# A change to a kernel

A Trainium2 kernel in Tile. Each change is traced through the code before it is run; then its result is given, and at the end why.

## The inputs

From the reference program:

~~~python
kernel_name = 'mk_macaron_d1_jaxref_r8_b4f904'
~~~

The reference program's inputs, by name, type and shape:

~~~text
L0_attn_u: float32 [8, 512, 128]
L0_attn_WA: float32 [128, 128]
L0_attn_WB: float32 [128, 128]
L0_attn_WAf: float32 [128, 128]
L0_attn_WBf: float32 [128, 128]
L0_attn_w1: float32 [1, 128]
L0_attn_w2: float32 [1, 128]
L0_attn_b: float32 [1]
L0_attn_Wc: float32 [1, 128]
L0_ffn_centroids: float32 [64, 128]
L0_ffn_expert_biases: float32 [64]
L0_ffn_Ws_up: float32 [128, 64]
L0_ffn_Ws_down: float32 [64, 128]
L0_ffn_W_up: float32 [64, 128, 64]
L0_ffn_W_down: float32 [64, 64, 128]
~~~

## The kernel

This version passes the check below.

~~~python
from collections import deque
from contextlib import ExitStack
import concourse.bass as bass
import concourse.tile as tile
from concourse import mybir
from concourse.bass_types import dram_disjoint_views
from concourse.masks import make_identity
from concourse._compat import with_exitstack
F32 = mybir.dt.float32
I32 = mybir.dt.int32
AF = mybir.ActivationFunctionType
ALU = mybir.AluOpType
AX = mybir.AxisListType
P = 128
EPS_LN = 1e-5
EPS_W = 1e-8
LOWEST = -3.4028234663852886e38
GROUP = 2
SCALE_LAG = 9
DOWN_LAG = 11
CW_BUFS = 3
FIRST = 8
SHARED = (16, 24)
HID_BUFS = DOWN_LAG + 2
CHUNKS = [(0, (5, 6, 7))]
DENSE = [(0, s) for s in range(5)] + [(1, s) for s in range(8)]
LATER_X = (5, 6, 7, 2, 3, 4)
QUAD = 4
UNIT_LAG = 4
UNIT_PERIOD = 3
POOL_RATE = 1.25
BACK_BUFS = 7
ADD_LAG = 4
@with_exitstack
def macaron_kernel(
    ctx: ExitStack,
    tc: tile.TileContext,
    x: bass.AP,
    wb: bass.AP,
    wbf: bass.AP,
    w1: bass.AP,
    w2: bass.AP,
    b: bass.AP,
    centroids: bass.AP,
    expert_biases: bass.AP,
    ws_up: bass.AP,
    ws_down: bass.AP,
    w_up: bass.AP,
    w_down: bass.AP,
    out: bass.AP,
):
    nc = tc.nc
    B, T, D = x.shape
    E, _, F = w_up.shape
    NT = T // P
    NP = E // 2
    NG = NP // GROUP
    D1 = D + 1
    K = 8
    DU = F + D
    H = T // 2
    NH = NT // 2
    assert D == P and 2 * F == P and E == F and NT == 4 and NP % GROUP == 0
    const = ctx.enter_context(tc.tile_pool(name="const", bufs=1))
    resid = ctx.enter_context(tc.tile_pool(name="resid", bufs=1))
    norm = ctx.enter_context(tc.tile_pool(name="norm", bufs=2))
    route = ctx.enter_context(tc.tile_pool(name="route", bufs=2))
    small = ctx.enter_context(tc.tile_pool(name="small", bufs=4))
    cwp = ctx.enter_context(tc.tile_pool(name="cwp", bufs=CW_BUFS))
    hid = ctx.enter_context(tc.tile_pool(name="hid", bufs=HID_BUFS))
    unit = ctx.enter_context(tc.tile_pool(name="unit", bufs=2))
    chunk = ctx.enter_context(tc.tile_pool(name="chunk", bufs=1))
    back = ctx.enter_context(tc.tile_pool(name="back", bufs=BACK_BUFS))
    dram = ctx.enter_context(tc.tile_pool(name="dram", bufs=2, space=bass.MemoryType.DRAM))
    ps_up = ctx.enter_context(tc.tile_pool(name="ps_up", bufs=2, space=bass.MemoryType.PSUM))
    ps_y = ctx.enter_context(tc.tile_pool(name="ps_y", bufs=2, space=bass.MemoryType.PSUM))
    ps_m = ctx.enter_context(tc.tile_pool(name="ps_m", bufs=1, space=bass.MemoryType.PSUM))
    ps_un = ctx.enter_context(tc.tile_pool(name="ps_un", bufs=2, space=bass.MemoryType.PSUM))
    ctx.enter_context(tc.manual_schedule())
    xs = [
        resid.tile([P, NT, D], F32, tag=f"x{s}", name=f"x{s}") for s in range(B)
    ]
    ident = const.tile([P, P], F32, name="ident")
    make_identity(nc, ident)
    minus_half = const.tile([P, NT], F32, name="minus_half")
    nc.gpsimd.memset(minus_half, -0.5)
    warm = const.tile([P, 1], F32, name="warm")
    nc.scalar.activation(warm, ident[:, 0:1], AF.Silu)
    def load_x(s, a=0, e=NT):
        src = x[s].rearrange("(n p) d -> p n d", p=P)
        nc.sync.dma_start(out=xs[s][:, a:e, :], in_=src[:, a:e, :])
    wup = const.tile([P, E, F], F32, name="wup")
    wtwice = const.tile([P, E, D], F32, name="wtwice")
    wdn = const.tile([P, NP, D], F32, name="wdn")
    wsl = const.tile([P, 2, 2, F], F32, name="wsl")
    wsdn = const.tile([P, D], F32, name="wsdn")
    cent = const.tile([E, D], F32, name="cent")
    bias_bc = const.tile([P, E], F32, name="bias_bc")
    wb_sb = const.tile([D, D], F32, name="wb_sb")
    wbf_sb = const.tile([D, D], F32, name="wbf_sb")
    w12 = const.tile([P, 2, D], F32, name="w12")
    w12c = const.tile([D, 2], F32, name="w12c")
    b_bc = const.tile([P, 1], F32, name="b_bc")
    def load_up(e0, e1):
        nc.sync.dma_start(
            out=wup[:, e0:e1, :], in_=w_up[e0:e1].rearrange("e d f -> d e f")
        )
    def load_twice(e0, e1):
        for k in range(2):
            nc.sync.dma_start(
                out=wtwice[k * F : (k + 1) * F, e0:e1, :],
                in_=w_down[e0:e1].rearrange("e f d -> f e d"),
            )
    def load_down(e0, e1):
        nc.sync.dma_start(
            out=wdn[:, e0 // 2 : e1 // 2, :],
            in_=w_down[e0:e1].rearrange("(q two) f d -> (two f) q d", two=2),
        )
    load_x(0, 0, NH)
    load_x(0, NH, NT)
    nc.sync.dma_start(out=cent, in_=centroids)
    for k in range(2):
        nc.sync.dma_start(out=wsl[:, k, k, :], in_=ws_up)
    load_up(0, E // 8)
    nc.sync.dma_start(out=bias_bc, in_=expert_biases.partition_broadcast(P))
    load_up(E // 8, E // 4)
    load_up(E // 4, E // 2)
    load_up(E // 2, E)
    load_x(1)
    load_down(0, E // 4)
    load_down(E // 4, E // 2)
    def load_rest():
        for k in range(2):
            nc.sync.dma_start(out=wsdn[k * F : (k + 1) * F, :], in_=ws_down)
        load_down(E // 2, E)
        for s in LATER_X:
            load_x(s)
        nc.sync.dma_start(out=wb_sb, in_=wb)
        nc.sync.dma_start(out=wbf_sb, in_=wbf)
        nc.sync.dma_start(out=w12[:, 0, :], in_=w1[0].partition_broadcast(P))
        nc.sync.dma_start(out=w12[:, 1, :], in_=w2[0].partition_broadcast(P))
        with nc.allow_non_contiguous_dma(reason="two columns, once"):
            nc.sync.dma_start(out=w12c[:, 0:1], in_=w1.rearrange("o d -> d o"))
            nc.sync.dma_start(out=w12c[:, 1:2], in_=w2.rearrange("o d -> d o"))
        nc.sync.dma_start(out=b_bc, in_=b.partition_broadcast(P))
        for e in range(0, E, E // 4):
            load_twice(e, e + E // 4)
    def transposed(dst, src, rows):
        ps = ps_un.tile([P, 512], F32, tag="un", name="turn_ps")
        nc.tensor.transpose(ps[:, :rows], src, ident[:rows, :rows])
        nc.scalar.copy(dst, ps[:, :rows])
    turn_ps = ps_un.tile([P, 512], F32, tag="un", name="cent_ps")
    nc.tensor.transpose(turn_ps[:, :E], cent, ident[:E, :E])
    for k in range(2):
        nc.scalar.copy(wsl[:, k, 1 - k, :], turn_ps[:, :E])
    mix_b = const.tile([P, D1], F32, name="mix_b")
    mix_bf = const.tile([P, D1], F32, name="mix_bf")
    half_b = const.tile([P, 1], F32, name="half_b")
    def make_mix():
        for k, (dst, src) in enumerate(((mix_b, wb_sb), (mix_bf, wbf_sb))):
            transposed(dst[:, :D], src, D)
            ps = ps_un.tile([P, 512], F32, tag="un", name="gate_ps")
            nc.tensor.matmul(
                ps[:, 0:1], lhsT=src, rhs=w12c[:, k : k + 1], start=True, stop=True
            )
            nc.scalar.copy(dst[:, D:D1], ps[:, 0:1])
            yield
        nc.scalar.mul(half_b, b_bc, 0.5)
    G4 = max(len(seqs) for _, seqs in CHUNKS) * NT
    UNITS = G4 * P * K // P + E
    ones = const.tile([P, P], F32, name="ones")
    nc.gpsimd.memset(ones, 1.0)
    below = const.tile([P, P], F32, name="below")
    nc.gpsimd.memset(below, 0.0)
    nc.gpsimd.affine_select(
        out=below,
        in_=below,
        compare_op=ALU.is_ge,
        fill=1.0,
        base=0,
        pattern=[[-1, P]],
        channel_multiplier=1,
    )
    upto = const.tile([E, E], F32, name="upto")
    nc.gpsimd.tensor_tensor(upto, below[:E, :E], ident[:E, :E], ALU.add)
    count = const.tile([E, UNITS], F32, name="count")
    nc.gpsimd.iota(
        count,
        pattern=[[1, UNITS]],
        base=0,
        channel_multiplier=0,
        allow_small_or_imprecise_dtypes=True,
    )
    first_row = const.tile([E, UNITS], F32, name="first_row")
    nc.gpsimd.tensor_scalar(first_row, count, float(P), None, ALU.mult)
    zeros = const.tile([P, D], F32, name="zeros")
    nc.gpsimd.memset(zeros, 0.0)
    def stats(src, name, parts=1):
        st = small.tile([P, NT, nc.vector.BN_STATS_DIM], F32, tag="st", name=f"st_{name}")
        mv = small.tile([P, NT, nc.vector.BN_AGGR_DIM], F32, tag="mv", name=f"mv_{name}")
        rstd = small.tile([P, NT], F32, tag="rstd", name=f"rstd_{name}")
        for part in range(parts):
            js = range(part * NT // parts, (part + 1) * NT // parts)
            for j in js:
                nc.vector.bn_stats(st[:, j, :], src[:, j, :])
            for j in js:
                nc.vector.bn_aggr(mv[:, j, :], st[:, j, :])
            at = slice(js[0], js[-1] + 1)
            nc.gpsimd.tensor_scalar(rstd[:, at], mv[:, at, 1], EPS_LN, None, ALU.add)
            nc.gpsimd.tensor_tensor(rstd[:, at], rstd[:, at], minus_half[:, at], ALU.pow)
        return mv, rstd
    def normed(src, mv, rstd, name, keep):
        pool, tag = (norm, "u") if keep is None else (chunk, f"su{keep}")
        u = pool.tile([P, NT, D1], F32, tag=tag, name=f"u_{name}")
        for j in range(NT):
            nc.vector.tensor_scalar(
                u[:, j, :D],
                src[:, j, :],
                mv[:, j, 0:1],
                rstd[:, j : j + 1],
                ALU.subtract,
                ALU.mult,
            )
        return u
    def turned(dst, src, name, parts=1):
        for part in range(parts):
            js = range(part * NT // parts, (part + 1) * NT // parts)
            ps = ps_un.tile([P, len(js) * P], F32, tag="un", name=f"ps_{name}_{part}")
            for n, j in enumerate(js):
                nc.tensor.transpose(ps[:, n * P : (n + 1) * P], src[:, j, :D], ident)
            dst(js[0] * P, (js[-1] + 1) * P, ps)
    def mix(s, stream, keep):
        xt = xs[s]
        mv, rstd = stats(xt, f"mix{s}")
        yield
        u = normed(xt, mv, rstd, f"mix{s}", keep)
        for k, j in ((0, 0), (1, NT - 1)):
            ew = norm.tile([P, D], F32, tag="ew", name=f"ew{s}_{k}", bufs=1)
            nc.vector.tensor_tensor(ew, u[:, j, :D], w12[:, k, :], ALU.mult)
            nc.vector.tensor_reduce(u[:, j, D:D1], ew, AX.X, ALU.add)
        yield
        yield
        ut = norm.tile([P, T + 1], F32, tag=f"mix{stream}", name=f"mixt{s}", bufs=1)
        nc.gpsimd.memset(ut[:, 0:1], 0.0)
        nc.gpsimd.memset(ut[:, T : T + 1], 0.0)
        turned(lambda a, e, ps: nc.scalar.copy(ut[:, 1:T], ps[:, 1:T]), u, f"mixt{s}")
        yield
        yield
        for half in range(NT // 2):
            pfb = ps_m.tile([P, 2, D1], F32, tag=stream, name=f"pfb{s}_{half}")
            for k in range(2):
                j = 2 * half + k
                nc.tensor.matmul(
                    pfb[:, k, :],
                    lhsT=ut[:, j * P : (j + 1) * P],
                    rhs=mix_b,
                    start=True,
                    stop=False,
                )
                nc.tensor.matmul(
                    pfb[:, k, :],
                    lhsT=ut[:, j * P + 1 : (j + 1) * P + 1],
                    rhs=mix_bf,
                    start=False,
                    stop=True,
                )
            k, j, at = ((0, 0, 0), (1, NT - 1, P - 1))[half]
            nc.vector.scalar_tensor_tensor(
                pfb[:, k, :], u[:, j, :], ident[:, at : at + 1], pfb[:, k, :], ALU.mult, ALU.add
            )
            gam = small.tile([P, 2], F32, tag="gam", name=f"gam{s}_{half}")
            nc.scalar.activation(gam, pfb[:, :, D], AF.Tanh, bias=half_b, scale=0.5)
            yield
            sg = small.tile([P, 2], F32, tag="sg", name=f"sg{s}_{half}")
            nc.vector.tensor_scalar(sg, gam, 0.5, 0.5, ALU.mult, ALU.add)
            rest = small.tile([P, 2], F32, tag="rest", name=f"rest{s}_{half}")
            nc.vector.tensor_scalar(rest, gam, -0.5, 0.5, ALU.mult, ALU.add)
            for k in range(2):
                j = 2 * half + k
                nc.vector.scalar_tensor_tensor(
                    xt[:, j, :], pfb[:, k, :D], sg[:, k : k + 1], xt[:, j, :], ALU.mult, ALU.add
                )
                nc.vector.scalar_tensor_tensor(
                    xt[:, j, :], u[:, j, :D], rest[:, k : k + 1], xt[:, j, :], ALU.mult, ALU.add
                )
            yield
    items = DENSE
    uts = {}
    shared = {}
    cw_ts = {}
    cw_tiles = {}
    finished = set()
    def load_cw(g):
        i, q = divmod(g, NG)
        t = cwp.tile([P, GROUP, T], F32, tag="cw", name=f"cw{g}")
        rows = cw_ts[i][2 * GROUP * q : 2 * GROUP * (q + 1), :].rearrange(
            "(g two) t -> two g t", two=2
        )
        for e in range(2):
            nc.sync.dma_start(
                out=t[e * F : (e + 1) * F, :, :], in_=rows[e].partition_broadcast(F)
            )
        cw_tiles[g] = t
    class Item:
        pass
    def front(it, layer, s, name, parts=1, keep=None):
        if layer == 1:
            yield from mix(s, "a" if keep is None else "b", keep)
        mv, rstd = stats(xs[s], f"f{name}", parts)
        yield
        u = normed(xs[s], mv, rstd, f"f{name}", keep)
        it.u = u
        yield
        yield
        tag, bufs = ("ut", 2) if keep is None else ("mixb", 1)
        utt = norm.tile([P, T + 1], F32, tag=tag, name=f"ut{name}", bufs=bufs)
        ut = utt[:, :T]
        turned(lambda a, e, ps: nc.scalar.copy(ut[:, a:e], ps), u, f"ft{name}", parts)
        it.ut = ut
        yield
        sl = ps_un.tile([P, 2, H], F32, tag="un", name=f"sl{name}")
        tag, bufs = ("hsh", 4) if keep is None else ("hshb", 1)
        hsh = small.tile([P, H], F32, tag=tag, name=f"hsh{name}", bufs=bufs)
        lg = route.tile([P, H], F32, tag="lg", name=f"lg{name}")
        for k in range(2):
            nc.tensor.matmul(
                sl[:, k, :],
                lhsT=wsl[:, k, :, :].rearrange("d a f -> d (a f)"),
                rhs=ut[:, k * H : (k + 1) * H],
                start=True,
                stop=True,
            )
        for k in range(2):
            at, other = slice(k * F, (k + 1) * F), slice((1 - k) * F, (2 - k) * F)
            nc.vector.tensor_copy(lg[other, :], sl[other, k, :])
            nc.scalar.activation(hsh[at, :], sl[at, k, :], AF.Silu)
        it.hsh = hsh
        it.lg = lg
        yield
    def routing(it, name, half, stream, chosen=None):
        pa = ps_m.tile([P, NT, E], F32, tag=stream, name=f"pa{name}")
        for j in range(NH):
            nc.tensor.transpose(
                pa[:, 2 * j : 2 * j + 2, :].rearrange("p c e -> p (c e)"),
                it.lg[:, j * P : (j + 1) * P],
                ident,
            )
        yield
        biased = route.tile([P, NT, E], F32, tag="biased", name=f"biased{name}")
        nc.vector.tensor_tensor(
            biased, pa, bias_bc.unsqueeze(1).to_broadcast([P, NT, E]), ALU.add
        )
        sig = route.tile([P, NT, E], F32, tag="rsig", name=f"rsig{name}")
        nc.scalar.activation(sig, pa, AF.Sigmoid)
        top = route.tile([P, NT, 8], F32, tag="top", name=f"top{name}")
        left = route.tile([P, NT, E], F32, tag="left", name=f"left{name}")
        for j in range(NT):
            nc.vector.max(top[:, j, :], biased[:, j, :])
        yield
        for j in range(NT):
            nc.vector.match_replace(left[:, j, :], top[:, j, :], biased[:, j, :], LOWEST)
        yield
        if chosen is None:
            chosen = left
        if it.cw is None:
            it.cw = route.tile([P, NT, E], F32, tag="cw", name=f"cwtok{name}")
        cw = it.cw
        nc.vector.tensor_tensor(chosen, left, biased, ALU.not_equal)
        nc.vector.tensor_tensor(cw, sig, chosen, ALU.mult)
        yield
        tot = small.tile([P, NT], F32, tag="tot", name=f"tot{name}")
        nc.vector.tensor_reduce(tot, cw, AX.X, ALU.add)
        nc.vector.tensor_scalar(tot, tot, EPS_W, None, ALU.add)
        inv = small.tile([P, NT], F32, tag="inv", name=f"inv{name}")
        nc.vector.reciprocal(inv, tot)
        if half != 1.0:
            nc.vector.tensor_scalar(inv, inv, half, None, ALU.mult)
        nc.vector.tensor_tensor(
            cw, cw, inv.unsqueeze(2).to_broadcast([P, NT, E]), ALU.mult
        )
        yield
    def prep(i):
        layer, s = items[i]
        it = Item()
        it.cw = None
        for _ in front(it, layer, s, i, 2 if i == 0 else 1):
            yield
        uts[i] = it.ut
        shared[i] = it.hsh
        yield from routing(it, i, 1.0, "a")
        yield
        pc = ps_un.tile([P, H], F32, tag="un", name=f"pc{i}")
        for j in range(NH):
            nc.tensor.transpose(
                pc[:, j * P : (j + 1) * P],
                it.cw[:, 2 * j : 2 * j + 2, :].rearrange("p c e -> p (c e)"),
                ident,
            )
        cw_sb = route.tile([P, H], F32, tag="cw_sb", name=f"cw_sb{i}", bufs=1)
        nc.scalar.copy(cw_sb, pc)
        cw_t = dram.tile([E, T], F32, tag="cw_t", name=f"cw_t{i}")
        nc.sync.dma_start(out=cw_t[:, H:], in_=cw_sb[:E, :])
        nc.sync.dma_start(out=cw_t[:, :H], in_=cw_sb[E:, :])
        cw_ts[i] = cw_t
    def done(layer, s, at=slice(0, NT)):
        finished.add((layer, s))
        if layer == 1:
            dst = out[s].rearrange("(n p) d -> p n d", p=P)
            nc.sync.dma_start(out=dst[:, at, :], in_=xs[s][:, at, :])
    def finish(i, yt):
        layer, s = items[i]
        parts = 2 if i == len(items) - 1 else 1
        for part in range(parts):
            js = range(part * NT // parts, (part + 1) * NT // parts)
            po = ps_un.tile([P, len(js), D], F32, tag="un", name=f"po{i}_{part}")
            for n, j in enumerate(js):
                nc.tensor.transpose(po[:, n, :], yt[:, j * P : (j + 1) * P], ident)
            at = slice(js[0], js[-1] + 1)
            nc.vector.tensor_tensor(xs[s][:, at, :], po, xs[s][:, at, :], ALU.add)
            done(layer, s, at)
    class Chunk:
        pass
    pool_work = deque()
    coming_units = deque()
    def token_tile(r):
        j, c = divmod(r, 2)
        return j + (2 if c == 0 else 0)
    def sorted_chunk(n):
        layer, seqs = CHUNKS[n]
        while not all(layer == 0 or (0, s) in finished for s in seqs):
            yield
        ch = Chunk()
        g4 = len(seqs) * NT
        ch.units = g4 * K + E
        ch.rows = g4 * P * K
        ch.seqs, ch.layer, ch.n = seqs, layer, n
        xsort = nc.dram_tensor(f"xsort{n}", (ch.rows + P, D), F32, kind="Internal").ap()
        ch.xsort = xsort
        nc.sync.dma_start(out=xsort[ch.rows :, :], in_=zeros)
        ch.ysort = nc.dram_tensor(f"ysort{n}", (ch.units * P, D), F32, kind="Internal").ap()
        chosen = chunk.tile([P, G4, E], F32, tag="chosen", name=f"chosen{n}")
        weight = chunk.tile([P, G4, E], F32, tag="weight", name=f"weight{n}")
        sofar = chunk.tile([P, G4 + 1, E], F32, tag="sofar", name=f"sofar{n}")
        us = []
        nc.vector.tensor_scalar(sofar[:, 0, :], ones[:, :E], 0.0, None, ALU.mult)
        for q, s in enumerate(seqs):
            it = Item()
            it.cw = weight[:, q * NT : (q + 1) * NT, :]
            name = f"s{n}_{q}"
            for _ in front(it, layer, s, name, keep=q):
                yield
            us.append(it.u)
            for k in range(2):
                rows = slice(k * F, (k + 1) * F)
                ps = ps_un.tile([P, NH, D], F32, tag="un", name=f"sh{name}_{k}")
                for j in range(NH):
                    nc.tensor.matmul(
                        ps[:, j, :],
                        lhsT=it.hsh[rows, j * P : (j + 1) * P],
                        rhs=wsdn[rows, :],
                        start=True,
                        stop=True,
                    )
                at = slice(k * NH, (k + 1) * NH)
                nc.vector.scalar_tensor_tensor(
                    xs[s][:, at, :], ps, 0.5, xs[s][:, at, :], ALU.mult, ALU.add
                )
            yield
            yield from routing(it, name, 0.5, "b", chosen[:, q * NT : (q + 1) * NT, :])
            for r in range(q * NT, (q + 1) * NT):
                nc.vector.tensor_tensor(
                    sofar[:, r + 1, :], sofar[:, r, :], chosen[:, r, :], ALU.add
                )
            yield
        cps = ps_un.tile([P, 512], F32, tag="un", name=f"cps{n}")
        nc.tensor.matmul(cps[:E, :P], lhsT=sofar[:, g4, :], rhs=ones, start=True, stop=True)
        crep = chunk.tile([E, P], F32, tag="crep", name=f"crep{n}")
        nc.scalar.copy(crep, cps[:E, :P])
        yield
        over = chunk.tile([E, G4], F32, tag="over", name=f"over{n}")
        nc.vector.tensor_scalar(over[:, :g4], first_row[:, :g4], crep[:, 0:1], None, ALU.is_lt)
        num = chunk.tile([E, 1], F32, tag="num", name=f"num{n}")
        nc.vector.tensor_reduce(num, over[:, :g4], AX.X, ALU.add)
        nrep = chunk.tile([E, P], F32, tag="nrep", name=f"nrep{n}")
        nc.vector.tensor_scalar(nrep, ones[:E, :], num, float(P), ALU.mult, ALU.mult)
        short = chunk.tile([E, 1], F32, tag="short", name=f"short{n}")
        nc.vector.tensor_tensor(short, crep[:, 0:1], nrep[:, 0:1], ALU.subtract)
        yield
        eps = ps_un.tile([P, 512], F32, tag="un", name=f"eps{n}")
        nc.tensor.matmul(eps[:E, 0:1], lhsT=upto, rhs=num, start=True, stop=True)
        end = chunk.tile([E, 1], F32, tag="end", name=f"end{n}")
        nc.vector.tensor_copy(end, eps[:E, 0:1])
        behind = chunk.tile([E, UNITS], F32, tag="behind", name=f"behind{n}")
        nc.vector.tensor_scalar(
            behind[:, : ch.units], count[:, : ch.units], end, None, ALU.is_ge
        )
        yield
        ups = ps_un.tile([P, 2, 256], F32, tag="un", name=f"ups{n}")
        for k, lhsT in enumerate((short, ones[:E, 0:1])):
            nc.tensor.matmul(
                ups[0:1, k, : ch.units],
                lhsT=lhsT,
                rhs=behind[:, : ch.units],
                start=True,
                stop=True,
            )
        rowf = chunk.tile([1, UNITS], F32, tag="rowf", name=f"rowf{n}")
        nc.vector.tensor_tensor(
            rowf[:, : ch.units], ups[0:1, 0, : ch.units], first_row[0:1, : ch.units], ALU.add
        )
        ch.row = chunk.tile([1, UNITS], I32, tag="row", name=f"row{n}")
        nc.vector.tensor_scalar(
            ch.row[:, : ch.units], rowf[:, : ch.units], float(ch.rows), None, ALU.min
        )
        ch.expert = chunk.tile([1, UNITS], I32, tag="expert", name=f"expert{n}")
        nc.vector.tensor_scalar(
            ch.expert[:, : ch.units], ups[0:1, 1, : ch.units], float(E - 1), None, ALU.min
        )
        yield
        ch.place = []
        views = dram_disjoint_views(xsort, g4 * K)
        strict = below[:E, :E].unsqueeze(1).to_broadcast([E, NT, E])
        for q, s in enumerate(seqs):
            at = slice(q * NT, (q + 1) * NT)
            pos = ps_m.tile([P, 2, NT, E], F32, tag="b", name=f"pos{n}_{q}")
            for k, lhsT in enumerate((crep, nrep)):
                nc.tensor.matmul(
                    pos[:, k, :, :], lhsT=below, rhs=chosen[:, at, :], start=True, stop=False
                )
                nc.tensor.matmul(
                    pos[:, k, :, :], lhsT=ones, rhs=sofar[:, at, :], start=False, stop=False
                )
                nc.tensor.matmul(pos[:, k, :, :], lhsT=lhsT, rhs=strict, start=False, stop=True)
            yield
            key = chunk.tile([P, 2, NT, E], F32, tag="key", name=f"key{n}_{q}")
            for k in range(2):
                nc.vector.scalar_tensor_tensor(
                    key[:, k, :, :], pos[:, k, :, :], 1.0, chosen[:, at, :], ALU.add, ALU.mult
                )
            yield
            best = chunk.tile([P, 2, NT, K], F32, tag="best", name=f"best{n}_{q}")
            for k in range(2):
                for r in range(NT):
                    nc.vector.max(best[:, k, r, :], key[:, k, r, :])
                yield
            place = chunk.tile([P, 2, NT, K], I32, tag=f"place{q}", name=f"place{n}_{q}")
            nc.vector.tensor_scalar(place, best, -1.0, None, ALU.add)
            share = chunk.tile([P, NT, K], F32, tag=f"share{q}", name=f"share{n}_{q}")
            for r in range(NT):
                for k in range(K):
                    junk = small.tile([P, E], F32, tag="junk", name="junk", bufs=2)
                    nc.vector.scalar_tensor_tensor(
                        junk,
                        key[:, 0, r, :],
                        best[:, 0, r, k : k + 1],
                        weight[:, q * NT + r, :],
                        ALU.is_equal,
                        ALU.mult,
                        accum_out=share[:, r, k : k + 1],
                    )
                    if k % 4 == 3:
                        yield
            ch.place.append((place, share))
            for r in range(NT):
                for k in range(K):
                    pool_work.append(
                        lambda u=us[q], place=place, r=r, k=k, v=views[
                            (q * NT + r) * K + k
                        ]: nc.gpsimd.indirect_dma_start(
                            out=v,
                            out_offset=bass.IndirectOffsetOnAxis(
                                ap=place[:, 0, r, k : k + 1], axis=0
                            ),
                            in_=u[:, token_tile(r), :D],
                            in_offset=None,
                        )
                    )
        pool_work.append(lambda: coming_units.append(ch))
    def load_unit(ch, g):
        un = Item()
        un.ch, un.g = ch, g
        at = slice(QUAD * g, QUAD * (g + 1))
        _, rows = nc.values_load_multi_w_load_instructions(
            ch.row[0:1, at],
            engines=[mybir.EngineType.SP],
            min_val=0,
            max_val=ch.rows,
            skip_runtime_bounds_check_because="the rows are at most the last one here",
        )
        un.x = unit.tile([P, QUAD, D], F32, tag="ux", name=f"ux{ch.n}_{g}", bufs=3)
        for k in range(QUAD):
            nc.sync.dma_start(out=un.x[:, k, :], in_=ch.xsort[bass.ds(rows[k], P), :])
        return un
    def take(un, ks):
        if ks[0] == 0:
            at = slice(QUAD * un.g, QUAD * (un.g + 1))
            _, un.experts = nc.values_load_multi_w_load_instructions(
                un.ch.expert[0:1, at],
                engines=[mybir.EngineType.Activation],
                min_val=0,
                max_val=E - 1,
                skip_runtime_bounds_check_because="the experts are at most the last one here",
            )
            un.w = unit.tile([P, QUAD, DU], F32, tag="uw", name=f"uw{un.ch.n}_{un.g}")
        for k in ks:
            e = bass.ds(un.experts[k], 1)
            at = slice(k % 2 * F, (k % 2 + 1) * F)
            nc.scalar.copy(un.w[:, k, :F], wup[:, e, :].rearrange("p a f -> p (a f)"))
            nc.scalar.copy(un.w[at, k, F:], wtwice[at, e, :].rearrange("p a f -> p (a f)"))
    def turn_unit(un):
        ps = ps_un.tile([P, QUAD, P], F32, tag="un", name="unx")
        for k in range(QUAD):
            nc.tensor.transpose(ps[:, k, :], un.x[:, k, :], ident)
        un.xt = unit.tile([P, QUAD, P], F32, tag="uxt", name=f"uxt{un.ch.n}_{un.g}")
        nc.scalar.copy(un.xt, ps)
    def up_unit(un):
        ps = ps_un.tile([P, QUAD // 2, P], F32, tag="un", name="unh")
        for k in range(QUAD):
            q, half = divmod(k, 2)
            nc.tensor.matmul(
                ps[half * F : (half + 1) * F, q, :],
                lhsT=un.w[:, k, :F],
                rhs=un.xt[:, k, :],
                start=True,
                stop=True,
            )
        un.h = unit.tile([P, QUAD // 2, P], F32, tag="uh", name=f"uh{un.ch.n}_{un.g}")
        nc.scalar.activation(un.h, ps, AF.Silu)
    def down_unit(un):
        two = [ps_un.tile([P, QUAD // 2, D], F32, tag="un", name="uny") for _ in range(2)]
        for k in range(QUAD):
            q, half = divmod(k, 2)
            rows = slice(half * F, (half + 1) * F)
            nc.tensor.matmul(
                two[half][:, q, :],
                lhsT=un.h[rows, q, :],
                rhs=un.w[rows, k, F:],
                start=True,
                stop=True,
            )
        un.y = unit.tile([P, QUAD // 2, 2, D], F32, tag="uy", name=f"uy{un.ch.n}_{un.g}")
        nc.scalar.copy(un.y[:, :, 0, :], two[0])
        nc.vector.tensor_copy(un.y[:, :, 1, :], two[1])
    def store_unit(un):
        dst = un.ch.ysort.rearrange("(u p) d -> p u d", p=P)
        nc.sync.dma_start(
            out=dst[:, QUAD * un.g : QUAD * (un.g + 1), :],
            in_=un.y.rearrange("p q a d -> p (q a) d"),
        )
        un.ch.stored += 1
        if un.ch.stored == un.ch.units // QUAD:
            combine(un.ch)
    sums = deque()
    def combine(ch):
        for q, s in enumerate(ch.seqs):
            place, share = ch.place[q]
            for r in range(NT):
                for k in range(K):
                    pool_work.append(
                        lambda s=s, r=r, k=k, place=place, share=share: gather(
                            ch, s, r, k, place, share
                        )
                    )
    def gather(ch, s, r, k, place, share):
        t = back.tile([P, D], F32, tag="back", name="back")
        nc.gpsimd.indirect_dma_start(
            out=t,
            out_offset=None,
            in_=ch.ysort,
            in_offset=bass.IndirectOffsetOnAxis(ap=place[:, 1, r, k : k + 1], axis=0),
        )
        def add():
            j = token_tile(r)
            nc.vector.scalar_tensor_tensor(
                xs[s][:, j, :], t, share[:, r, k : k + 1], xs[s][:, j, :], ALU.mult, ALU.add
            )
            if k == K - 1 and r == NT - 1:
                done(ch.layer, s)
        sums.append((step + ADD_LAG, add))
    hs = {}
    ys = {}
    later = {}
    def up(n):
        i, pair = divmod(n, NP)
        ph = ps_up.tile([P, T], F32, tag="ph", name=f"ph{n}")
        w = wup[:, 2 * pair : 2 * pair + 2, :].rearrange("d e f -> d (e f)")
        nc.tensor.matmul(ph, lhsT=w, rhs=uts[i], start=True, stop=True)
        h = hid.tile([P, T], F32, tag="h", name=f"h{n}")
        nc.scalar.activation(h, ph, AF.Silu)
        hs[n] = h
    def scale(n):
        group, g = divmod(n, GROUP)
        h = hs[n]
        nc.vector.tensor_tensor(h, h, cw_tiles[group][:, g, :], ALU.mult)
        if g == GROUP - 1:
            cw_tiles.pop(group)
            if group + CW_BUFS < len(items) * NG:
                load_cw(group + CW_BUFS)
    def down(n):
        i, pair = divmod(n, NP)
        if pair == 0 and i not in ys:
            ys[i] = ps_y.tile([P, T], F32, tag="y", name=f"y{i}")
        nc.tensor.matmul(
            ys[i],
            lhsT=wdn[:, pair, :],
            rhs=hs.pop(n),
            start=pair == 0 and i % 2 == 0,
            stop=pair == NP - 1,
        )
        if i % 2 == 0 and pair in SHARED:
            last = i + 1 == len(items)
            if not last and i + 1 not in ys:
                ys[i + 1] = ps_y.tile([P, T], F32, tag="y", name=f"y{i + 1}")
            k = SHARED.index(pair)
            for at, item in sorted([(k, i)] + ([] if last else [(1 - k, i + 1)])):
                rows = slice(at * F, (at + 1) * F)
                nc.tensor.matmul(
                    ys[item][:, at * H : (at + 1) * H],
                    lhsT=wsdn[rows, :],
                    rhs=shared[item][rows, :],
                    start=item > i and k == 0,
                    stop=False,
                )
        if pair == NP - 1:
            yt = norm.tile([P, T], F32, tag="yt", name=f"yt{i}", bufs=1)
            y = ys.pop(i)
            if i == len(items) - 1:
                nc.scalar.mul(yt[:, :H], y[:, :H], 0.5)
                nc.vector.tensor_scalar(yt[:, H:], y[:, H:], 0.5, None, ALU.mult)
            else:
                nc.scalar.mul(yt, y, 0.5)
            later[n + 2] = lambda: finish(i, yt)
    total = len(items) * NP
    def beside():
        for n in range(len(CHUNKS)):
            yield from sorted_chunk(n)
    def unit_stages(un):
        return [
            (UNIT_LAG, lambda: take(un, range(0, 2))),
            (UNIT_LAG, lambda: turn_unit(un)),
            (UNIT_LAG + 1, lambda: take(un, range(2, QUAD))),
            (UNIT_LAG + 1, lambda: up_unit(un)),
            (UNIT_LAG + 2, lambda: down_unit(un)),
            (UNIT_LAG + 3, lambda: store_unit(un)),
        ]
    step = 0
    running = []
    credit = 0.0
    next_unit = 0
    current = None
    def background():
        nonlocal credit, next_unit, current
        if prepping[0] is not None and next(prepping[0], prepping) is prepping:
            prepping[0] = None
        while sums and sums[0][0] <= step:
            sums.popleft()[1]()
        running.sort(key=lambda x: (x[0], x[1]))
        while running and running[0][0] <= step:
            running.pop(0)[2]()
        if current is None and coming_units:
            current = coming_units.popleft()
            current.g = current.stored = 0
            next_unit = step + 1
        if current is not None and step >= next_unit:
            un = load_unit(current, current.g)
            for at, what in unit_stages(un):
                running.append((step + at, len(running) + 100 * step, what))
            current.g += 1
            if current.g == current.units // QUAD:
                current = None
            next_unit = step + UNIT_PERIOD
        credit = min(credit + POOL_RATE, 4.0)
        while pool_work and credit >= 1.0:
            pool_work.popleft()()
            credit -= 1.0
    prepping = [None]
    coming = prep(0)
    while 0 not in shared:
        next(coming)
    mixing = make_mix()
    n = -1
    for n in range(total + DOWN_LAG):
        step = n
        i, pair = divmod(n, NP)
        if n < total:
            if pair == 0 and i > 0:
                for _ in coming or ():
                    pass
            if i > 0 and pair == 1 or i == 0 and pair == FIRST:
                for _ in coming or ():
                    pass
                if i == 0:
                    for g in range(CW_BUFS):
                        load_cw(g)
                    load_rest()
                    prepping[0] = beside()
                coming = prep(i + 1) if i + 1 < len(items) else None
                if i + 1 < len(items):
                    layer, s = items[i + 1]
                    while layer == 1 and (0, s) not in finished:
                        step += 1
                        background()
            up(n)
        if 0 <= n - SCALE_LAG < total:
            scale(n - SCALE_LAG)
        if n >= DOWN_LAG:
            down(n - DOWN_LAG)
        if n - DOWN_LAG in later:
            later.pop(n - DOWN_LAG)()
        if coming is not None and n < total:
            next(coming, None)
        if i == 1 and n < total:
            next(mixing, None)
        background()
    for k in sorted(later):
        later[k]()
    while prepping[0] or pool_work or running or current or coming_units or sums:
        step += 1
        background()
_INS = [
    "L0_attn_u",
    "L0_attn_WB",
    "L0_attn_WBf",
    "L0_attn_w1",
    "L0_attn_w2",
    "L0_attn_b",
    "L0_ffn_centroids",
    "L0_ffn_expert_biases",
    "L0_ffn_Ws_up",
    "L0_ffn_Ws_down",
    "L0_ffn_W_up",
    "L0_ffn_W_down",
]
_OUTS = [((8, 512, 128), "float32")]
def kernel(**inputs):
    import numpy as _np
    import concourse.bacc as _bacc
    import concourse.tile as _tile
    from concourse import mybir as _mybir
    from concourse.bass_utils import run_bass_kernel_spmd as _run
    nc = _bacc.Bacc("TRN2", target_bir_lowering=False, num_devices=1)
    arrays, args = {}, []
    for name in _INS:
        a = _np.ascontiguousarray(inputs[name])
        arrays[f"in_{name}_dram"] = a
        args.append(nc.dram_tensor(f"in_{name}_dram", a.shape, _mybir.dt.from_np(a.dtype), kind="ExternalInput").ap())
    for i, (shape, dtype) in enumerate(_OUTS):
        dt = _mybir.dt.from_np(_np.dtype(dtype))
        args.append(nc.dram_tensor(f"out_{i}_dram", shape, dt, kind="ExternalOutput").ap())
    with _tile.TileContext(nc) as tc:
        macaron_kernel(tc, *args)
    r = _run(nc, [arrays], core_ids=[0])
    return r.results[0]["out_0_dram"]
~~~

## The check

Each version is built for the chip and then run in the instruction-level simulator with its race detector on. The run must end, and the outputs must be finite and agree with the reference within bounds. A version can fail by a data race, a semaphore race, a deadlock, NaN or inf, wrong values, a read of memory that it has not written, or a refusal by the build. The simulator fills memory that was never written with NaN and refuses most reads of bytes that still belong to an earlier tile. Tile gives a tile its slot at its first write; tiles of one tag take their slots in the order in which the code first writes them, while other ready work may be reordered; a deadlock over slots is found when the kernel is built.

## Change 1, to the kernel above

~~~diff
--- before.py
+++ after.py
@@ -16,20 +16,21 @@
 EPS_W = 1e-8
 LOWEST = -3.4028234663852886e38
 GROUP = 2
-SCALE_LAG = 9
-DOWN_LAG = 11
-CW_BUFS = 3
-FIRST = 8
+SCALE_LAG = 12
+DOWN_LAG = 14
+CW_BUFS = 6
+FIRST = 11
 SHARED = (16, 24)
 HID_BUFS = DOWN_LAG + 2
 CHUNKS = [(0, (5, 6, 7))]
 DENSE = [(0, s) for s in range(5)] + [(1, s) for s in range(8)]
-LATER_X = (5, 6, 7, 2, 3, 4)
+LATER_X = (5, 2, 6, 7, 3, 4)
+CHUNK_DELAY = 6
 QUAD = 4
 UNIT_LAG = 4
 UNIT_PERIOD = 3
 POOL_RATE = 1.25
-BACK_BUFS = 7
+BACK_BUFS = 6
 ADD_LAG = 4
 @with_exitstack
 def macaron_kernel(
@@ -57,7 +58,6 @@
     NG = NP // GROUP
     D1 = D + 1
     K = 8
-    DU = F + D
     H = T // 2
     NH = NT // 2
     assert D == P and 2 * F == P and E == F and NT == 4 and NP % GROUP == 0
@@ -90,8 +90,7 @@
         src = x[s].rearrange("(n p) d -> p n d", p=P)
         nc.sync.dma_start(out=xs[s][:, a:e, :], in_=src[:, a:e, :])
     wup = const.tile([P, E, F], F32, name="wup")
-    wtwice = const.tile([P, E, D], F32, name="wtwice")
-    wdn = const.tile([P, NP, D], F32, name="wdn")
+    wdn = const.tile([P, E, D], F32, name="wdn")
     wsl = const.tile([P, 2, 2, F], F32, name="wsl")
     wsdn = const.tile([P, D], F32, name="wsdn")
     cent = const.tile([E, D], F32, name="cent")
@@ -105,17 +104,13 @@
         nc.sync.dma_start(
             out=wup[:, e0:e1, :], in_=w_up[e0:e1].rearrange("e d f -> d e f")
         )
-    def load_twice(e0, e1):
+    def load_down(e0, e1, odd):
+        dst = wdn.rearrange("f (q two) d -> two f q d", two=2)[odd]
+        src = w_down[e0:e1].rearrange("(q two) f d -> two f q d", two=2)
         for k in range(2):
             nc.sync.dma_start(
-                out=wtwice[k * F : (k + 1) * F, e0:e1, :],
-                in_=w_down[e0:e1].rearrange("e f d -> f e d"),
-            )
-    def load_down(e0, e1):
-        nc.sync.dma_start(
-            out=wdn[:, e0 // 2 : e1 // 2, :],
-            in_=w_down[e0:e1].rearrange("(q two) f d -> (two f) q d", two=2),
-        )
+                out=dst[k * F : (k + 1) * F, e0 // 2 : e1 // 2, :], in_=src[k ^ odd]
+            )
     load_x(0, 0, NH)
     load_x(0, NH, NT)
     nc.sync.dma_start(out=cent, in_=centroids)
@@ -127,14 +122,17 @@
     load_up(E // 4, E // 2)
     load_up(E // 2, E)
     load_x(1)
-    load_down(0, E // 4)
-    load_down(E // 4, E // 2)
+    load_down(0, E // 2, 0)
     def load_rest():
         for k in range(2):
             nc.sync.dma_start(out=wsdn[k * F : (k + 1) * F, :], in_=ws_down)
-        load_down(E // 2, E)
-        for s in LATER_X:
+        yield
+        load_down(E // 2, E, 0)
+        yield
+        yield
+        for s in LATER_X[:2]:
             load_x(s)
+            yield
         nc.sync.dma_start(out=wb_sb, in_=wb)
         nc.sync.dma_start(out=wbf_sb, in_=wbf)
         nc.sync.dma_start(out=w12[:, 0, :], in_=w1[0].partition_broadcast(P))
@@ -143,8 +141,15 @@
             nc.sync.dma_start(out=w12c[:, 0:1], in_=w1.rearrange("o d -> d o"))
             nc.sync.dma_start(out=w12c[:, 1:2], in_=w2.rearrange("o d -> d o"))
         nc.sync.dma_start(out=b_bc, in_=b.partition_broadcast(P))
-        for e in range(0, E, E // 4):
-            load_twice(e, e + E // 4)
+        yield
+        for s in LATER_X[2:]:
+            load_x(s)
+            yield
+            yield
+        for e in range(0, E, E // 8):
+            load_down(e, e + E // 8, 1)
+            yield
+            yield
     def transposed(dst, src, rows):
         ps = ps_un.tile([P, 512], F32, tag="un", name="turn_ps")
         nc.tensor.transpose(ps[:, :rows], src, ident[:rows, :rows])
@@ -293,12 +298,11 @@
     def load_cw(g):
         i, q = divmod(g, NG)
         t = cwp.tile([P, GROUP, T], F32, tag="cw", name=f"cw{g}")
-        rows = cw_ts[i][2 * GROUP * q : 2 * GROUP * (q + 1), :].rearrange(
-            "(g two) t -> two g t", two=2
-        )
+        rows = cw_ts[i][:, GROUP * q : GROUP * (q + 1), :]
         for e in range(2):
             nc.sync.dma_start(
-                out=t[e * F : (e + 1) * F, :, :], in_=rows[e].partition_broadcast(F)
+                out=t[e * F : (e + 1) * F, :, :].rearrange("p g t -> p (g t)"),
+                in_=rows[e].rearrange("g t -> (g t)").partition_broadcast(F),
             )
         cw_tiles[g] = t
     class Item:
@@ -398,9 +402,12 @@
             )
         cw_sb = route.tile([P, H], F32, tag="cw_sb", name=f"cw_sb{i}", bufs=1)
         nc.scalar.copy(cw_sb, pc)
-        cw_t = dram.tile([E, T], F32, tag="cw_t", name=f"cw_t{i}")
-        nc.sync.dma_start(out=cw_t[:, H:], in_=cw_sb[:E, :])
-        nc.sync.dma_start(out=cw_t[:, :H], in_=cw_sb[E:, :])
+        cw_t = dram.tile([2, NP, T], F32, tag="cw_t", name=f"cw_t{i}")
+        for k in range(2):
+            nc.sync.dma_start(
+                out=cw_t[:, :, (1 - k) * H : (2 - k) * H].rearrange("two q t -> q two t"),
+                in_=cw_sb[k * E : (k + 1) * E, :],
+            )
         cw_ts[i] = cw_t
     def done(layer, s, at=slice(0, NT)):
         finished.add((layer, s))
@@ -425,8 +432,14 @@
     def token_tile(r):
         j, c = divmod(r, 2)
         return j + (2 if c == 0 else 0)
+    def at_rows(column):
+        rows = small.tile([P, 1], I32, tag="rows", name="rows", bufs=8)
+        nc.vector.tensor_copy(rows, column)
+        return bass.IndirectOffsetOnAxis(ap=rows, axis=0)
     def sorted_chunk(n):
         layer, seqs = CHUNKS[n]
+        for _ in range(CHUNK_DELAY if n == 0 else 0):
+            yield
         while not all(layer == 0 or (0, s) in finished for s in seqs):
             yield
         ch = Chunk()
@@ -512,9 +525,17 @@
         nc.vector.tensor_scalar(
             ch.row[:, : ch.units], rowf[:, : ch.units], float(ch.rows), None, ALU.min
         )
-        ch.expert = chunk.tile([1, UNITS], I32, tag="expert", name=f"expert{n}")
+        quads = ch.units // QUAD
+        ch.expert = chunk.tile([1, UNITS // QUAD, QUAD + 2], I32, tag="expert", name=f"expert{n}")
         nc.vector.tensor_scalar(
-            ch.expert[:, : ch.units], ups[0:1, 1, : ch.units], float(E - 1), None, ALU.min
+            ch.expert[:, :quads, :QUAD],
+            ups[0:1, 1, : ch.units].rearrange("o (q k) -> o q k", k=QUAD),
+            float(E - 1),
+            None,
+            ALU.min,
+        )
+        nc.vector.tensor_scalar(
+            ch.expert[:, :quads, QUAD:], ch.expert[:, :quads, 1:QUAD:2], 1, None, ALU.bitwise_xor
         )
         yield
         ch.place = []
@@ -568,9 +589,7 @@
                             (q * NT + r) * K + k
                         ]: nc.gpsimd.indirect_dma_start(
                             out=v,
-                            out_offset=bass.IndirectOffsetOnAxis(
-                                ap=place[:, 0, r, k : k + 1], axis=0
-                            ),
+                            out_offset=at_rows(place[:, 0, r, k : k + 1]),
                             in_=u[:, token_tile(r), :D],
                             in_offset=None,
                         )
@@ -593,20 +612,22 @@
         return un
     def take(un, ks):
         if ks[0] == 0:
-            at = slice(QUAD * un.g, QUAD * (un.g + 1))
             _, un.experts = nc.values_load_multi_w_load_instructions(
-                un.ch.expert[0:1, at],
+                un.ch.expert[0:1, un.g, :],
                 engines=[mybir.EngineType.Activation],
                 min_val=0,
                 max_val=E - 1,
                 skip_runtime_bounds_check_because="the experts are at most the last one here",
             )
-            un.w = unit.tile([P, QUAD, DU], F32, tag="uw", name=f"uw{un.ch.n}_{un.g}")
+            un.wu = unit.tile([P, QUAD, F], F32, tag="uwu", name=f"uwu{un.ch.n}_{un.g}")
+            un.wd = unit.tile([P, QUAD // 2, D], F32, tag="uwd", name=f"uwd{un.ch.n}_{un.g}")
         for k in ks:
+            q, half = divmod(k, 2)
+            at = slice(half * F, (half + 1) * F)
             e = bass.ds(un.experts[k], 1)
-            at = slice(k % 2 * F, (k % 2 + 1) * F)
-            nc.scalar.copy(un.w[:, k, :F], wup[:, e, :].rearrange("p a f -> p (a f)"))
-            nc.scalar.copy(un.w[at, k, F:], wtwice[at, e, :].rearrange("p a f -> p (a f)"))
+            nc.scalar.copy(un.wu[:, k, :], wup[:, e, :].rearrange("p a f -> p (a f)"))
+            e = bass.ds(un.experts[QUAD + q if half else k], 1)
+            nc.scalar.copy(un.wd[at, q, :], wdn[at, e, :].rearrange("p a f -> p (a f)"))
     def turn_unit(un):
         ps = ps_un.tile([P, QUAD, P], F32, tag="un", name="unx")
         for k in range(QUAD):
@@ -619,7 +640,7 @@
             q, half = divmod(k, 2)
             nc.tensor.matmul(
                 ps[half * F : (half + 1) * F, q, :],
-                lhsT=un.w[:, k, :F],
+                lhsT=un.wu[:, k, :],
                 rhs=un.xt[:, k, :],
                 start=True,
                 stop=True,
@@ -634,7 +655,7 @@
             nc.tensor.matmul(
                 two[half][:, q, :],
                 lhsT=un.h[rows, q, :],
-                rhs=un.w[rows, k, F:],
+                rhs=un.wd[rows, q, :],
                 start=True,
                 stop=True,
             )
@@ -667,7 +688,7 @@
             out=t,
             out_offset=None,
             in_=ch.ysort,
-            in_offset=bass.IndirectOffsetOnAxis(ap=place[:, 1, r, k : k + 1], axis=0),
+            in_offset=at_rows(place[:, 1, r, k : k + 1]),
         )
         def add():
             j = token_tile(r)
@@ -702,7 +723,7 @@
             ys[i] = ps_y.tile([P, T], F32, tag="y", name=f"y{i}")
         nc.tensor.matmul(
             ys[i],
-            lhsT=wdn[:, pair, :],
+            lhsT=wdn[:, 2 * pair, :],
             rhs=hs.pop(n),
             start=pair == 0 and i % 2 == 0,
             stop=pair == NP - 1,
@@ -750,8 +771,9 @@
     current = None
     def background():
         nonlocal credit, next_unit, current
-        if prepping[0] is not None and next(prepping[0], prepping) is prepping:
-            prepping[0] = None
+        for run in (loading, prepping):
+            if run[0] is not None and next(run[0], run) is run:
+                run[0] = None
         while sums and sums[0][0] <= step:
             sums.popleft()[1]()
         running.sort(key=lambda x: (x[0], x[1]))
@@ -760,7 +782,7 @@
         if current is None and coming_units:
             current = coming_units.popleft()
             current.g = current.stored = 0
-            next_unit = step + 1
+            next_unit = step + 3
         if current is not None and step >= next_unit:
             un = load_unit(current, current.g)
             for at, what in unit_stages(un):
@@ -774,6 +796,7 @@
             pool_work.popleft()()
             credit -= 1.0
     prepping = [None]
+    loading = [None]
     coming = prep(0)
     while 0 not in shared:
         next(coming)
@@ -792,7 +815,7 @@
                 if i == 0:
                     for g in range(CW_BUFS):
                         load_cw(g)
-                    load_rest()
+                    loading[0] = load_rest()
                     prepping[0] = beside()
                 coming = prep(i + 1) if i + 1 < len(items) else None
                 if i + 1 < len(items):
~~~

### Trace

1. Hunks in order.
- Constants: lags 12/14, `CW_BUFS` 6, `FIRST` 11, `HID_BUFS` becomes 16, `LATER_X` reordered, `CHUNK_DELAY` 6, `BACK_BUFS` 6.
- `DU` and `wtwice` go; `wdn` grows to [P, E, D].
- `load_down` takes `odd`; `load_rest` becomes a generator.
- `load_cw` and `cw_t` use a [2, NP, T] DRAM layout.
- `at_rows` adds tag `rows`, 8 slots, for both indirect DMAs.
- `ch.expert` becomes [1, 40, 6] with an xor column pair.
- `take`, `up_unit`, `down_unit` use `wu` and `wd`.
- `down` reads `wdn[:, 2 * pair, :]`.
- `background` steps `loading`; first unit starts at `step + 3`.

2. Sizes: E=64, F=64, NP=32, NG=16, T=512, G4=12, UNITS=12*8+64=160. SBUF changes in bytes, small tiles padded to 32: hid +6144, cwp +12288, wtwice -32768, wdn +16384, unit weights 6144 to 4096 (-2048), back -512, rows +256, expert +320. Net is +64. The total must be formed, since the margin is unknown.

3. Full sum:
- const 58336
- resid 16384
- norm 15040 (u 4160, ew 512, mixa 2080, mixb 2080, ut 4160, yt 2048)
- route 11520
- small 7168
- cwp 24576
- hid 32768
- unit 20480
- chunk 23232
- back 3072

The sum is 212576. The Trainium skill's SBUF page gives about 208 KiB usable, 224 less 16, which is 212992. That leaves a few hundred bytes. A seventh `back` slot would have given 213088, so the cut to 6 is what makes it fit. PSUM pools are untouched.

4. Does `wdn` hold the right experts? `dst = ...[odd]` selects slots 2q+odd. Half k receives `src[k ^ odd]`, expert 2q+(k^odd). Even slot: half 0 is 2q and half 1 is 2q+1, the old pair layout, so `wdn[:, 2 * pair, :]` is unchanged in content. Odd slot: half 0 is 2q+1 and half 1 is 2q. In general half 0 of slot e is expert e, half 1 is expert e^1. For odd k, `take` reads half 1 at `un.experts[QUAD + q]`, which is e^1, and so gets expert e. The extra columns come from `1:QUAD:2`, k=1 and 3, matching q=0 and 1.

5. Is the xor legal? `ch.expert[:, :quads, 1:QUAD:2], 1, None, ALU.bitwise_xor` is int32 in and out on VectorE. The Trainium skill's DVE operand page says bit-vector mode passes raw bits and takes the immediate as a raw 32-bit pattern; the code passes the integer 1. How the builder encodes it is not printed. Values stay in 0..63, within `max_val=E - 1`. The output columns 4 and 5 are disjoint from the input, and 160 units give exactly 40 quads. All six loaded columns are written.

6. Is each late load traced before its first reader? `loading` starts in the background of step 11: wsdn 11, even second half 12, idle 13, x5 14, x2 15, mix weights 16, x6 17, x7 19, x3 21, x4 23, odd slots 25, 27, ... 39. Readers:
- `down` of pair 16 comes at step 30; `wsdn` is read first by `sorted_chunk`, at step 22.
- `sorted_chunk` yields six times (11 to 16) and reads x5 at 17, x6 at about 29, x7 at about 41.
- prep(2) reads x2 from step 33.
- `make_mix` starts at 32.
- Odd slots wait for the first unit, well after step 90.

All are loaded first.

7. cw tiles: step 11 drains prep(0) and then writes six tiles into six slots. `scale(0)` runs at 12. Group 10 of item i ends with `scale(32i+21)` at step 32i+33 and calls `load_cw(16(i+1))`. `cw_ts[i+1]` exists, since coming is drained at step 32(i+1). Each load follows the scale that frees its slot. The last `load_cw` on item i is at group 9, step 32i+31, before prep(i+2) writes its own `cw_t`.

8. cw layout: the write goes from `cw_sb[k * E : ...]`, shape [64, 256], to `q two t`, shape [32, 2, 256]. Counts match at 16384, and source row 2q+two lands at [two, q]. Only the ranks differ; whether the builder demands equal shapes is not printed, so a residual risk remains. The source partition step stays in dim 0. `load_cw` reads two contiguous rows, 1024 elements, broadcast to 64 partitions: half e gets expert 2*(2q+g)+e, as before.

9. hid: `up(n)` precedes `down(n-14)`, so 15 tiles are live against 16 slots. `shared[i+1]` is needed at step 32i+30; for i=0 prep(1) began at 11 and sets it in about six trips, and a layer 1 prep from 32i+1 needs about fifteen. Both close.

10. `at_rows`: a VectorE copy of an int32 column, values at most 20480, exact in fp32. Eight slots; each is released by its indirect DMA. The copy is traced just before that DMA, and the DMA reads it under tracking. No cycle is formed by the copies: copy m waits for DMA m-8, whose own copy is earlier.

11. `back` with 6 slots: pool credit sits at 4 when `combine` runs. The gathers go 4, 1, 1, 1 in steps s to s+3, seven in all, while the first `add` is traced at s+4. The seventh gather therefore needs a slot whose last reader is traced later. Is that a cycle? The GpSimd queue stops at gather 7 until add 1 on VectorE, and add 1 needs only gather 1. A VectorE instruction between them that depends on later GpSimd work would close a cycle.

12. Timing for that. The chunk preparation ends near step 93, scatters near 119, the first unit near 122, the last store and `combine` near 246. prep(8) began at 225 and takes about 20 trips, so it is finished. Between gather 7 (249) and the adds (250) VectorE gets `scale` and little else, with inputs from sync DMAs and ScalarE; the `sums` loop precedes new pool work. No engine cycle results. Only a scheduler that refused to run the ready add past the blocked gather would fail. In steady state five are live. The last gathers fall near step 320, and done(0,5..7) precede preps 10, 11, 12 at 289, 321, 353.

13. `wd`: `take` writes both halves of q=0, then q=1, before `down_unit`. `rhs=un.wd[rows, q, :]` and `un.h[rows, q, :]` start on the same partitions. Every former use of `un.w` is replaced.

14. Weighing: the values agree throughout, and memory fits by a few hundred bytes. Riskiest is the seventh `back` tile; the line that closes it is `while sums and sums[0][0] <= step`, which traces the adds before new pool work. Next come the unequal DMA ranks and the integer immediate. A pass is forecast, with deadlock at build the main alternative.

Verdict before the run: it passes the check (chance of passing: 72 in 100).

### Result

The version deadlocked.

~~~text
DeadlockException: Deadlock detected!
Tile back_7163 (needed by I-7168, InstDMACopy from kernel.py::687) is waiting for a slot of tag 'back' (without tag= or offset=, a tile's tag is its name) of pool 'back' (bufs=6); all of that tag's slots are held by back_7102, back_7108, back_7115, back_7122, back_7129, back_7157.
Tile cw147_7276 (needed by I-7277, InstDMACopy from kernel.py::303) is waiting for a slot of tag 'cw' of pool 'cwp' (bufs=6); all of that tag's slots are held by cw141_6945, cw142_6981, cw143_7013, cw144_7140, cw145_7197, cw146_7233.
If the tiles on a line above must be live at the same time, raise bufs= for their tag or give some of them another tag.
  line 873, in kernel: with _tile.TileContext(nc) as tc:
~~~

## Trying a fix

back_7163 waits while six `back` tiles are held. Recounted, scatters end at step 144 and `combine` runs at 271, not step 12's 246. So at n=289 (0, 5) is unfinished, and the wait loop runs `step` to 299. Five gathers are then pending; the closing `background()` issues two more. `step = n` rewinds to 290, so their adds, due from 300, stay untraced. The gather blocks GpSimd; `mix` at n=292 queues `memset(ut...)` behind it, and its VectorE update of `pfb` at 294 needs that. The adds follow: a cycle. `scale(283)` at 295 is stuck too, hence cw147. `CHUNK_DELAY`, `FIRST` and `step + 3` set it off. One repair is a clock that never rewinds and adds traced within six tiles; a seventh slot exceeds SBUF.

~~~diff
--- before.py
+++ after.py
@@ -32,5 +32,5 @@
 POOL_RATE = 1.25
 BACK_BUFS = 6
-ADD_LAG = 4
+ADD_LAG = 3
 @with_exitstack
 def macaron_kernel(
@@ -804,5 +804,5 @@
     n = -1
     for n in range(total + DOWN_LAG):
-        step = n
+        step += 1
         i, pair = divmod(n, NP)
         if n < total:
~~~

The opening burst becomes 4+1+1 gathers before four adds are traced, so six tiles suffice. After the wait loop at most four calls are pending, five gathers, and no later step rewinds the clock. Sequences 6 and 7 finish before n=321 and n=353. Sizes do not change; only relative uses of `step` shift. What the deadlock may have hidden is wrong values, chiefly the integer immediate of `bitwise_xor`; that risk is moderate. Chance of passing: 84 in 100.

The patched version failed with a data race.

~~~text
PsumBankConflict: PSUM bank conflict (core 0): PE WRITE(y12_8813) and the earlier PE WRITE(y12_8813) both use PSUM bank 2, partitions 0-31, and nothing orders them: the earlier instruction is PE instruction #1658 and engine PE is only synchronized with PE instructions through #1654. PSUM collision: two Tensor Engine matmuls from different row tiles (stationary operands at SBUF partitions 0 and 64, tiling mode 64x128) write the same PSUM bank quadrant (partitions 0-127 and 0-127) without ordering. The PE array runs different row tiles of one tiling mode concurrently; on trn2 this is NRT error 1004 (PSUM_COLLISION) at 4 or more fp32 columns per matmul and silently wrong sums at 1-2 columns. Order the two with a semaphore wait, or put them on different banks. (neuron-cc's scheduler fences such pairs, in a pass concourse does not run; Tile serializes the accesses to each PSUM bank.)
[cut]
~~~

### A second try, on top of the first

The deadlock is gone; another fault that it hid shows. Two matmuls from `wsdn` partitions 0 and 64 write y12; the text after is cut. `down` puts them at `SHARED` pairs 16 and 24. With `DOWN_LAG` 14, pair 16 of item 12 falls at n=384+16+14=414, the other at 422. `up(n)` waits for the Silu of `ph` n-2, but `up` ends at 415, which vouches for PE only through `up(413)`: likely #1654, with #1658 the write at 414. Later `down` calls wait on older `scale` results. Lag 11 put the write at 411. A repair needs `up(N+3)` after write N, so N at most 412 and pair at most 14. Pair 12 gives 410, keeping the new lag.

~~~diff
--- before.py
+++ after.py
@@ -21,5 +21,5 @@
 CW_BUFS = 6
 FIRST = 11
-SHARED = (16, 24)
+SHARED = (12, 24)
 HID_BUFS = DOWN_LAG + 2
 CHUNKS = [(0, (5, 6, 7))]
~~~

The write at 410 is covered by `up(413)`, with two more to spare. For other items `shared[i + 1]` is now needed at 32i+26; preparation sets it by 32i+15, or step 16 for item 1, and `wsdn` is loaded from step 11. The `y` slot is released by the copy traced at 32i+13, so two slots suffice. The `start` flags keep their order. Wrong values from the xor or a later race remain possible. Chance of passing: 85 in 100.

The patched version passed the check.

The pass confirms that both faults are cured for the check; the patched version was not run on a chip. The need for the shorter lag is not proven. Given up are the shared matmul's place at pair 16 and one step of add lag. Incrementing `step` inside `background`, in place of its other assignments, would also keep the clock from rewinding. "A repair needs `up(N+3)`" is too strong: the message allows any semaphore wait that orders the two, or different banks. The first try's counts are off by one: the last scatter is issued at 143, the entry that opens the units runs at 144, `combine` runs at 272, the wait loop ends at 300, and the pending adds fall due from 301. The cause stands.

## Why change 1 failed

By the code, a slot of `back` is freed by an `add` stamped with `step`, so a rewind while gathers are pending can put the `add` behind work that waits for the blocked gather. Before the change, the count finishes sequence 5 at 288, ahead of the wait at 289, with seven slots.

By the message, two row tiles of one tiling mode may write one PSUM bank quadrant only in order. Queue order does not give it; `up`, waiting for its `ph` slot, did at lag 11.

On a chip. The build stops while the instructions are being ordered, so no program exists and nothing reaches a chip.

The trace in hindsight. Step 11 found the right resource; step 12 then took a steady state of five live tiles without checking that `step` is monotone. The start burst of seven that step 11 counted is not where the build stopped.

Step 10's "No cycle is formed by the copies" leaves out that DMA m-8 may itself wait for a `back` slot. After the rewind the copy eight gathers after the blocked one is traced at n=296, ahead of the adds on VectorE, so the copies would close a cycle too.

Step 12 put the scatters' end near 119. 96 scatters at 1.25 per step, four from saved credit, starting near 69, end near 143. Its 246 for `combine` is therefore false, and so is its `done(0,5)` ahead of 289: only the wait loop, which the trace never visited, puts it before prep 10. The first unit near 122 and the gathers near 249 and 320 fall with it, and at 272 `prep(9)`, begun at 257, is still in `routing`. Its "No engine cycle results" is false.

Step 14's closing line, `while sums and sums[0][0] <= step`, is the test that fails to fire.

Step 9 checked the larger lag for live tiles and for `shared[i+1]`. It did not ask what orders the two `wsdn` matmuls of the last item once `up` has ended, and no other step did.

To carry over. When a change delays background work or trims a pool whose slots are freed by step-stamped callbacks, check whether the step counter can rewind while callbacks are pending, including through wait loops and resets, and recount rate-limited queues to see whether those loops now run. When a lag grows, check at the loop's tail that the waits which ordered two row tiles on one PSUM bank still fall between them.
